# Residual linear layer with language-biased top-two gated low-rank experts

A Trainium2 kernel in raw Bass, and a series of changes to it. Each change is traced through the code, then its result is given.

The kernel splits 2048 tokens into 16 tiles of 128 and adds to x a base product and a gated low-rank expert term. Except in tile 0's first heads matmul, each float32 operand of a product is split into a rounded part and a remainder, and the tensor engine sums three products per chunk of 128 input columns into `base_ps` and `heads_ps`, which rotate over three slots. The scalar engine makes most of the rounded parts and the exponentials, gpsimd makes the remainders of x, and the vector engine handles weight remainders, top-two gates and the output sums. The sync engine issues most loads and all stores, while the scalar engine issues two early loads. Counting semaphores order everything, with hardware loops over groups of three tiles and unrolled code for the first and last tiles.

## The reference

~~~python
import numpy as np
import jax
import jax.numpy as jnp
def _softmax(x, axis=-1):
    return jax.nn.softmax(x, axis=axis)
def _gelu(x):
    return jax.nn.gelu(x, approximate=True)
def _silu(x):
    return jax.nn.silu(x)
def _sigmoid(x):
    return jax.nn.sigmoid(x)
def _layernorm(x, axis=-1, eps=1e-05):
    m = jnp.mean(x, axis=axis, keepdims=True)
    v = jnp.var(x, axis=axis, keepdims=True)
    return (x - m) / jnp.sqrt(v + eps)
def _scatter_add(tgt, idx, src, axis=0):
    return tgt.at[idx].add(src)
def _segment_sum(src, seg, n):
    return jax.ops.segment_sum(src, seg, n)
kernel_name = 'mk_cond_resid_d1_seqx_r8_9592f3'
def setup_inputs(seed: int=0):
    np.random.seed(seed)
    _w = jnp.asarray
    def _rec_inputs():
        import jax
        import jax.numpy as jnp
        _rk = jax.random.key(seed)
        x = -0.000125 + 0.9999 * jax.random.normal(jax.random.fold_in(_rk, 1), (64, 32, 512), jnp.float32)
        _lenS = 32 - jax.random.randint(jax.random.fold_in(_rk, 7), (64,), 0, max(1, 32 // 4) + 1, jnp.int32)
        _lenS2 = 32 - jax.random.randint(jax.random.fold_in(_rk, 8), (64,), 0, max(1, 32 // 4) + 1, jnp.int32)
        itok_B_0_7 = jax.random.randint(jax.random.fold_in(_rk, 11), (64,), 0, 8, jnp.int32)
        return (x, itok_B_0_7)
    x, itok_B_0_7 = _rec_inputs()
    def _L0_cond_setup():
        import jax, jax.numpy as jnp
        import numpy as np
        TOP_K = 2
        LANG_BIAS = 5.0
        SCALING = 32.0 / 16.0
        LANGUAGE_PAD_ID = -1
        key = jax.random.key(seed)
        ks = jax.random.split(key, 6)
        B, T, D, O, E, R = (4, 256, 512, 512, 8, 16)
        x = jax.random.normal(ks[0], (B, T, D), dtype=jnp.float32)
        language_ids = jax.random.randint(ks[1], (B,), 0, E).astype(jnp.int64)
        W = jax.random.normal(ks[2], (O, D), dtype=jnp.float32) * (1.0 / np.sqrt(D))
        Wr = jax.random.normal(ks[3], (E, D), dtype=jnp.float32) * (1.0 / np.sqrt(D))
        A = jax.random.normal(ks[4], (E, R, D), dtype=jnp.float32) * (1.0 / np.sqrt(D))
        Bm = jax.random.normal(ks[5], (O, R), dtype=jnp.float32) * 0.0
        Bm = jnp.broadcast_to(Bm, (E, O, R)) + jax.random.normal(ks[5], (E, O, R), dtype=jnp.float32) * 0.02
        return {'x': x, 'language_ids': language_ids, 'W': W, 'Wr': Wr, 'A': A, 'B': Bm}
    _L0_cond_all = _L0_cond_setup()
    _L0_cond_in = {k: v for k, v in _L0_cond_all.items() if k in ('W', 'Wr', 'A', 'B')}
    del _L0_cond_all
    return {'x': x, 'itok_B_0_7': itok_B_0_7, 'L0_cond_W': _L0_cond_in['W'], 'L0_cond_Wr': _L0_cond_in['Wr'], 'L0_cond_A': _L0_cond_in['A'], 'L0_cond_B': _L0_cond_in['B']}
def reference(x, itok_B_0_7, L0_cond_W, L0_cond_Wr, L0_cond_A, L0_cond_B):
    import jax
    import jax.numpy as jnp
    def _L0_cond_ref(x, language_ids, W, Wr, A, B):
        import jax, jax.numpy as jnp
        import numpy as np
        TOP_K = 2
        LANG_BIAS = 5.0
        SCALING = 32.0 / 16.0
        LANGUAGE_PAD_ID = -1
        base = jnp.einsum('btd,od->bto', x, W)
        E = Wr.shape[0]
        logits = jnp.einsum('btd,ed->bte', x.astype(jnp.float32), Wr.astype(jnp.float32))
        expert_targets = language_ids
        valid = expert_targets >= 0
        tgt = jnp.where(valid, expert_targets, 0)
        bias = jax.nn.one_hot(tgt, E, dtype=logits.dtype) * LANG_BIAS
        bias = jnp.where(valid[:, None], bias, 0.0)
        logits = logits + bias[:, None, :]
        topw, topi = jax.lax.top_k(logits, TOP_K)
        weights = jax.nn.softmax(topw, axis=-1)
        gates = jnp.sum(jax.nn.one_hot(topi, E, dtype=weights.dtype) * weights[..., None], axis=-2)
        gates = gates.astype(x.dtype)
        h = jnp.einsum('btd,erd->bter', x, A)
        lora_out = jnp.einsum('bter,bte,eor->bto', h, gates, B)
        return base + SCALING * lora_out
    x = x + _L0_cond_ref(x, itok_B_0_7, L0_cond_W, L0_cond_Wr, L0_cond_A, L0_cond_B)
    return x
_drawn_inputs = setup_inputs
def setup_inputs(seed=0):
    import zlib
    import numpy as np
    out = dict(_drawn_inputs(seed))
    spreads = {}
    factors = {'L0_cond_Wr': 5.002}
    for name, (base, spread) in spreads.items():
        noise = np.random.default_rng([zlib.crc32(name.encode()), seed]).standard_normal(out[name].shape)
        drawn = base * np.exp(spread * noise) if base else spread * noise
        out[name] = jnp.asarray(drawn.astype(out[name].dtype))
    for name, factor in factors.items():
        out[name] = (out[name] * factor).astype(out[name].dtype)
    return out
~~~

## The kernel

This version passes the check below.

~~~python
import concourse.bass as bass
from concourse import mybir
from contextlib import ExitStack
FP32 = mybir.dt.float32
FP32R = mybir.dt.float32r
BF16 = mybir.dt.bfloat16
I32 = mybir.dt.int32
U32 = mybir.dt.uint32
ALU = mybir.AluOpType
ACT = mybir.ActivationFunctionType
P = 128
SEQS, SEQ_LEN, D = 64, 32, 512
O = 512
E, R = 8, 16
TOKENS = SEQS * SEQ_LEN
TILES = TOKENS // P
KC = D // P
BANK = 512
ER = E * R
BASE = O // 2
REST = O - BASE
HEADS = REST + ER + E
SLOTS = 3
LANG_BIAS = 5.0
SCALING = 2.0
WARM_UP = 7
WIDTH = HEADS + BASE
FIRST = (0, 1)
FIRST_X = len(FIRST) * P
IDS = 4
GROUPS = 4
GROUPED = GROUPS * SLOTS
def cond_resid_program(nc: bass.Bass, first: bass.AP, xT: bass.AP, x: bass.AP,
                       b: bass.AP, out: bass.AP):
    ctx = ExitStack()
    with ctx:
        def sb(name, shape, dt=FP32):
            return ctx.enter_context(nc.sbuf_tensor(name, shape, dt))
        def ps(name):
            return ctx.enter_context(nc.psum_tensor(name, [P, BANK], FP32))
        def sem(name):
            return ctx.enter_context(nc.semaphore(name))
        first_sb = sb("first_sb", [P, KC, FIRST_X + IDS + WIDTH])
        xT_sb = sb("xT_sb", [P, TILES - len(FIRST), KC * P])
        x_sb = sb("x_sb", [P, TILES, D])
        out_sb = sb("out_sb", [P, TILES, O])
        w_hi = sb("w_hi", [P, KC, WIDTH], FP32R)
        w_lo = sb("w_lo", [P, KC, WIDTH], FP32R)
        b_sb = sb("b_sb", [ER, O])
        b_hi = sb("b_hi", [ER, O], FP32R)
        b_lo = sb("b_lo", [ER, O], FP32R)
        expert = sb("expert", [P, E], I32)
        bias = sb("bias", [P, E])
        ident = sb("ident", [P, P])
        x_hi = sb("x_hi", [P, SLOTS, KC * P], FP32R)
        x_lo = sb("x_lo", [P, SLOTS, KC * P], FP32R)
        gh = [sb(f"gh{s}", [P, ER]) for s in range(SLOTS)]
        ghT_hi = [sb(f"ghT_hi{s}", [ER, P], FP32R) for s in range(SLOTS)]
        ghT_lo = [sb(f"ghT_lo{s}", [ER, P], FP32R) for s in range(SLOTS)]
        logits = sb("logits", [P, E])
        top = sb("top", [P, E])
        top_at = sb("top_at", [P, E], U32)
        top_atf = sb("top_atf", [P, 2])
        e2 = sb("e2", [P, 1])
        den = sb("den", [P, 1])
        rden = sb("rden", [P, 1])
        second = sb("second", [P, E])
        gate = sb("gate", [P, E])
        base_ps = [ps(f"base_ps{s}") for s in range(SLOTS)]
        heads_ps = [ps(f"heads_ps{s}") for s in range(SLOTS)]
        ghT_ps = ps("ghT_ps")
        warm_ps = ps("warm_ps")
        x_landed = sem("x_landed")
        xT_third = sem("xT_third")
        xT_group = sem("xT_group")
        x_group = sem("x_group")
        xT_last = sem("xT_last")
        x_last = sem("x_last")
        wh_landed = sem("wh_landed")
        wb_landed = sem("wb_landed")
        wb1_landed = sem("wb1_landed")
        chunk_landed = [sem(f"chunk_landed{k}") for k in range(1, KC)]
        b_landed = sem("b_landed")
        out_stored = sem("out_stored")
        ident_zeroed = sem("ident_zeroed")
        ident_made = sem("ident_made")
        expert_made = sem("expert_made")
        bias_made = sem("bias_made")
        wh_hi_made = sem("wh_hi_made")
        w_hi_made = sem("w_hi_made")
        w_lo_made = sem("w_lo_made")
        b_hi_made = sem("b_hi_made")
        b_lo_made = sem("b_lo_made")
        chunk_hi_made = sem("chunk_hi_made")
        chunk_lo_made = sem("chunk_lo_made")
        x_hi_made = sem("x_hi_made")
        x_lo_made = sem("x_lo_made")
        heads_done = sem("heads_done")
        base_done = sem("base_done")
        logits_made = sem("logits_made")
        top_made = sem("top_made")
        top_at_made = sem("top_at_made")
        top_atf_made = sem("top_atf_made")
        e2_made = sem("e2_made")
        den_made = sem("den_made")
        rden_made = sem("rden_made")
        second_made = sem("second_made")
        gate_made = sem("gate_made")
        gh_made = sem("gh_made")
        transposed = sem("transposed")
        ghT_hi_made = sem("ghT_hi_made")
        ghT_lo_made = sem("ghT_lo_made")
        lora_heads_done = sem("lora_heads_done")
        lora_base_done = sem("lora_base_done")
        heads_read = sem("heads_read")
        out_made = sem("out_made")
        last_x_placed = sem("last_x_placed")
        heads_cols, base_cols, all_cols = slice(0, HEADS), slice(HEADS, WIDTH), slice(0, WIDTH)
        chunks = [slice(k * P, (k + 1) * P) for k in range(KC)]
        first_x = [first_sb[:, k, 0:FIRST_X].rearrange("p (t c) -> p t c", c=P) for k in range(KC)]
        ids_at = FIRST_X
        ids_sb = first_sb[:, 0, ids_at:ids_at + 1].bitcast(I32)
        w_sb = first_sb[:, :, FIRST_X + IDS:]
        w = first[:, :, FIRST_X + IDS:]
        block = ctx.enter_context(nc.Block())
        @block.sync
        def _(sp):
            def load(dst, src, t, n, landed):
                sp.dma_start(dst[:, bass.ds(t, n), :], src[:, bass.ds(t, n), :]).then_inc(landed, 16)
            def store(t, n):
                sp.dma_start(out[:, bass.ds(t, n), :], out_sb[:, bass.ds(t, n), :]).then_inc(out_stored, 16)
            def load_xT(t, n, landed):
                load(xT_sb, xT, t - len(FIRST), n, landed)
            sp.dma_start(first_sb[:, 0, 0:FIRST_X + IDS], first[:, 0, 0:FIRST_X + IDS]).then_inc(x_landed, 16)
            sp.dma_start(w_sb[:, 0, base_cols], w[:, 0, base_cols]).then_inc(wb_landed, 16)
            sp.dma_start(w_sb[:, 1, base_cols], w[:, 1, base_cols]).then_inc(wb1_landed, 16)
            for k in range(2, KC):
                sp.dma_start(first_sb[:, k, :], first[:, k, :]).then_inc(chunk_landed[k - 1], 16)
            load_xT(2, 1, xT_third)
            sp.dma_start(b_sb[:, :], b).then_inc(b_landed, 16)
            load_xT(3, SLOTS, xT_group)
            load(x_sb, x, 0, SLOTS, x_group)
            with sp.Fori(0, GROUPS - 2) as g:
                sp.wait_ge(xT_group, 16 * g + 16)
                sp.wait_ge(x_group, 16 * g + 16)
                load_xT(SLOTS * g + 3 + SLOTS, SLOTS, xT_group)
                load(x_sb, x, SLOTS * g + SLOTS, SLOTS, x_group)
            sp.wait_ge(x_group, 16 * (GROUPS - 1))
            load(x_sb, x, GROUPED - SLOTS, SLOTS, x_group)
            load_xT(GROUPED, TILES - GROUPED, xT_last)
            load(x_sb, x, GROUPED, TILES - GROUPED, x_last)
            with sp.Fori(0, GROUPS) as g:
                sp.wait_ge(out_made, SLOTS * g + SLOTS)
                store(SLOTS * g, SLOTS)
            for t in range(GROUPED, TILES - 2):
                sp.wait_ge(out_made, t + 1)
                store(t, 1)
            for t in range(TILES - 2, TILES):
                sp.wait_ge(heads_read, t + 1)
                sp.dma_start(out[:, t, BASE:O], out_sb[:, t, BASE:O]).then_inc(out_stored, 16)
                sp.wait_ge(out_made, t + 1)
                sp.dma_start(out[:, t, 0:BASE], out_sb[:, t, 0:BASE]).then_inc(out_stored, 16)
            sp.wait_ge(out_stored, 16 * (GROUPS + TILES - 2 - GROUPED + 4))
        @block.gpsimd
        def _(pool):
            nc.gpsimd.memset(ident[:, :], 0.0).then_inc(ident_zeroed, 1)
            nc.gpsimd.iota(expert[:, :], pattern=[[1, E]], base=0, channel_multiplier=0).then_inc(expert_made, 1)
            pool.wait_ge(ident_zeroed, 1)
            nc.gpsimd.affine_select(out=ident[:, :], in_=ident[:, :], compare_op=ALU.not_equal, fill=1.0, base=0,
                                    pattern=[[-1, P]], channel_multiplier=1).then_inc(ident_made, 1)
            def x_lower(t, s):
                pool.wait_ge(x_hi_made, t - 1)
                nc.gpsimd.tensor_tensor(x_lo[:, s, :], xT_sb[:, t - len(FIRST), :], x_hi[:, s, :].bitcast(FP32),
                                        ALU.subtract).then_inc(x_lo_made, 1)
            def chunk_lower(k, tiles):
                nc.gpsimd.tensor_tensor(x_lo[:, tiles, chunks[k]], first_x[k][:, tiles, :],
                                        x_hi[:, tiles, chunks[k]].bitcast(FP32), ALU.subtract).then_inc(chunk_lo_made, 1)
            for k in range(KC):
                pool.wait_ge(chunk_hi_made, k + 1)
                if k == 1:
                    chunk_lower(k, slice(0, 1))
                    chunk_lower(k, slice(1, 2))
                else:
                    chunk_lower(k, slice(0, 2))
            pool.wait_ge(b_lo_made, 1)
            x_lower(2, 2)
            with pool.Fori(0, GROUPS) as g:
                for j in range(3, 3 + SLOTS):
                    x_lower(SLOTS * g + j, j % SLOTS)
            for t in range(3 + GROUPED, TILES):
                x_lower(t, t % SLOTS)
        @block.scalar
        def _(act):
            def chunk_upper(k):
                nc.scalar.activation(x_hi[:, 0:2, chunks[k]], first_x[k], ACT.Copy).then_inc(chunk_hi_made, 1)
            def w_upper(k, cols):
                nc.scalar.activation(w_hi[:, k, cols], w_sb[:, k, cols], ACT.Copy).then_inc(w_hi_made, 1)
            def x_upper(t, s, landed, count):
                act.wait_ge(landed, count)
                if not (isinstance(t, int) and t < SLOTS):
                    act.wait_ge(base_done, t - SLOTS + 1)
                nc.scalar.activation(x_hi[:, s, :], xT_sb[:, t - len(FIRST), :], ACT.Copy).then_inc(x_hi_made, 1)
            def ghT_upper(t, s, src=ghT_ps):
                act.wait_ge(transposed, t + 1)
                nc.scalar.activation(ghT_hi[s][:, :], src[:, 0:P], ACT.Copy).then_inc(ghT_hi_made, 1)
            def exponential(t):
                act.wait_ge(top_made, t + 1)
                nc.scalar.activation(e2[:, :], top[:, 0:1], ACT.Exp, scale=-1.0,
                                     bias=top[:, 1:2]).then_inc(e2_made, 1)
            act.dma_start(w_sb[:, 0, heads_cols], w[:, 0, heads_cols]).then_inc(wh_landed, 16)
            act.dma_start(first_sb[:, 1, 0:FIRST_X + IDS + HEADS],
                          first[:, 1, 0:FIRST_X + IDS + HEADS]).then_inc(chunk_landed[0], 16)
            act.wait_ge(x_landed, 16)
            chunk_upper(0)
            act.wait_ge(wb_landed, 16)
            w_upper(0, base_cols)
            for k in range(1, KC):
                act.wait_ge(chunk_landed[k - 1], 16)
                chunk_upper(k)
                if k == 1:
                    act.wait_ge(wb1_landed, 16)
                    w_upper(k, base_cols)
                else:
                    w_upper(k, all_cols)
            x_upper(2, 2, xT_third, 16)
            act.wait_ge(b_landed, 16)
            nc.scalar.activation(b_hi[:, :], b_sb[:, :], ACT.Copy).then_inc(b_hi_made, 1)
            exponential(0)
            def step(t, j, landed, count):
                x_upper(t + 1, (j + 1) % SLOTS, landed, count)
                ghT_upper(t - 1, (j - 1) % SLOTS)
                exponential(t)
            exponential(1)
            ghT_upper(0, 0)
            with act.Fori(0, GROUPS - 1) as g:
                for j in range(2, 2 + SLOTS):
                    step(SLOTS * g + j, j, xT_group, 16 * g + 16)
            for t in range(GROUPED - 1, TILES - 1):
                step(t, t, xT_last, 16)
            last = TILES - 1
            act.wait_ge(x_last, 16)
            act.wait_ge(out_made, last - SLOTS + 1)
            nc.scalar.activation(base_ps[last % SLOTS][:, 0:BASE], x_sb[:, last, 0:BASE],
                                 ACT.Copy).then_inc(last_x_placed, 1)
            exponential(last)
            ghT_upper(last - 1, (last - 1) % SLOTS)
            ghT_upper(last, last % SLOTS, warm_ps)
        @block.vector
        def _(dve):
            def ghT_lower(t, s, src=ghT_ps):
                dve.wait_ge(ghT_hi_made, t + 1)
                nc.vector.tensor_tensor(ghT_lo[s][:, :], src[:, 0:P], ghT_hi[s][:, :].bitcast(FP32),
                                        ALU.subtract).then_inc(ghT_lo_made, 1)
            def best_two(t, s):
                dve.wait_ge(heads_done, t + 1)
                nc.vector.tensor_tensor(logits[:, :], heads_ps[s][:, HEADS - E:HEADS], bias[:, :],
                                        ALU.add).then_inc(logits_made, 1)
                dve.wait_ge(bias_made, 1)
                dve.wait_ge(logits_made, t + 1)
                nc.vector.max(top[:, :], logits[:, :]).then_inc(top_made, 1)
                dve.wait_ge(bias_made, 1)
                dve.wait_ge(top_made, t + 1)
                nc.vector.max_index(top_at[:, :], top[:, :], logits[:, :]).then_inc(top_at_made, 1)
                dve.wait_ge(top_at_made, t + 1)
                nc.vector.tensor_copy(top_atf[:, :], top_at[:, 0:2]).then_inc(top_atf_made, 1)
                dve.wait_ge(e2_made, t + 1)
                nc.vector.tensor_scalar(den[:, :], e2[:, :], 1.0, 1.0 / SCALING, ALU.add, ALU.mult).then_inc(den_made, 1)
            def gates(t):
                dve.wait_ge(top_atf_made, t + 1)
                nc.vector.tensor_scalar(second[:, :], expert[:, :], top_atf[:, 1:2], e2[:, :],
                                        ALU.is_equal, ALU.mult).then_inc(second_made, 1)
                dve.wait_ge(den_made, t + 1)
                nc.vector.reciprocal(rden[:, :], den[:, :]).then_inc(rden_made, 1)
                dve.wait_ge(second_made, t + 1)
                nc.vector.scalar_tensor_tensor(gate[:, :], expert[:, :], top_atf[:, 0:1], second[:, :],
                                               ALU.is_equal, ALU.add).then_inc(gate_made, 1)
            def gated(t, s):
                dve.wait_ge(rden_made, t + 1)
                dve.wait_ge(gate_made, t + 1)
                nc.vector.scalar_tensor_tensor(
                    gh[s][:, :].rearrange("p (e r) -> p e r", r=R),
                    heads_ps[s][:, REST:REST + ER].rearrange("p (e r) -> p e r", r=R), rden[:, :],
                    gate[:, :].rearrange("p (e a) -> p e a", a=1).to_broadcast([P, E, R]),
                    ALU.mult, ALU.mult).then_inc(gh_made, 1)
            def out_rest(t, s, landed, count):
                dve.wait_ge(lora_heads_done, t + 1)
                dve.wait_ge(landed, count)
                nc.vector.tensor_tensor(out_sb[:, t, BASE:O], heads_ps[s][:, 0:REST], x_sb[:, t, BASE:O],
                                        ALU.add).then_inc(heads_read, 1)
            def out_base(t, s):
                dve.wait_ge(lora_base_done, t + 1)
                nc.vector.tensor_tensor(out_sb[:, t, 0:BASE], base_ps[s][:, 0:BASE], x_sb[:, t, 0:BASE],
                                        ALU.add).then_inc(out_made, 1)
            def step(t, j, landed, count):
                s, before = j % SLOTS, (j - 1) % SLOTS
                ghT_lower(t - 1, before)
                best_two(t, s)
                gates(t)
                gated(t, s)
                out_rest(t - 1, before, landed, count)
                out_base(t - 1, before)
            def w_lower(k, cols):
                nc.vector.tensor_tensor(w_lo[:, k, cols], w_sb[:, k, cols], w_hi[:, k, cols].bitcast(FP32),
                                        ALU.subtract).then_inc(w_lo_made, 1)
            def heads_upper(k):
                nc.vector.tensor_copy(w_hi[:, k, heads_cols], w_sb[:, k, heads_cols]).then_inc(wh_hi_made, 1)
            dve.wait_ge(wh_landed, 16)
            heads_upper(0)
            dve.wait_ge(wh_hi_made, 1)
            w_lower(0, heads_cols)
            dve.wait_ge(w_hi_made, 1)
            w_lower(0, base_cols)
            dve.wait_ge(expert_made, 1)
            dve.wait_ge(x_landed, 16)
            nc.vector.tensor_scalar(bias[:, :], expert[:, :], ids_sb, LANG_BIAS, ALU.is_equal,
                                    ALU.mult).then_inc(bias_made, 1)
            dve.wait_ge(chunk_landed[0], 16)
            heads_upper(1)
            dve.wait_ge(wh_hi_made, 2)
            w_lower(1, heads_cols)
            dve.wait_ge(w_hi_made, 2)
            w_lower(1, base_cols)
            for k in range(2, KC):
                dve.wait_ge(w_hi_made, k + 1)
                w_lower(k, heads_cols)
                w_lower(k, base_cols)
            dve.wait_ge(b_hi_made, 1)
            nc.vector.tensor_tensor(b_lo[:, :], b_sb[:, :], b_hi[:, :].bitcast(FP32),
                                    ALU.subtract).then_inc(b_lo_made, 1)
            best_two(0, 0)
            gates(0)
            gated(0, 0)
            best_two(1, 1)
            ghT_lower(0, 0)
            gates(1)
            gated(1, 1)
            out_rest(0, 0, x_group, 16)
            out_base(0, 0)
            step(2, 2, x_group, 16)
            step(3, 3, x_group, 16)
            with dve.Fori(1, GROUPS) as g:
                for j in range(1, 1 + SLOTS):
                    step(SLOTS * g + j, j, x_group, 16 * g + 16)
            for t in range(GROUPED + 1, TILES - 2):
                step(t, t, x_last, 16)
            t0, t1, t2 = range(TILES - 3, TILES)
            s0, s1, s2 = t0 % SLOTS, t1 % SLOTS, t2 % SLOTS
            ghT_lower(t0, s0)
            best_two(t1, s1)
            gates(t1)
            gated(t1, s1)
            out_rest(t0, s0, x_last, 16)
            out_base(t0, s0)
            best_two(t2, s2)
            ghT_lower(t1, s1)
            gates(t2)
            gated(t2, s2)
            out_rest(t1, s1, x_last, 16)
            out_base(t1, s1)
            ghT_lower(t2, s2, warm_ps)
            out_rest(t2, s2, x_last, 16)
            dve.wait_ge(lora_base_done, t2 + 1)
            nc.vector.tensor_copy(out_sb[:, t2, 0:BASE], base_ps[s2][:, 0:BASE]).then_inc(out_made, 1)
        @block.tensor
        def _(pe):
            def product(dst, s, cols, k, n, last_n=2):
                xs = x_lo if n == 2 else x_hi
                ws = w_lo if n == 1 else w_hi
                return nc.tensor.matmul(dst, xs[:, s, chunks[k]], ws[:, k, cols],
                                        start=(k == 0 and n == 0), stop=(k == KC - 1 and n == last_n))
            def heads_product(s, k, n, last_n=2):
                return product(heads_ps[s][:, 0:HEADS], s, heads_cols, k, n, last_n)
            def base_product(s, k, n):
                return product(base_ps[s][:, 0:BASE], s, base_cols, k, n)
            def heads(s, ks):
                for k in ks:
                    for n in range(3):
                        last = heads_product(s, k, n)
                return last
            def base(s, ks):
                for k in ks:
                    for n in range(3):
                        last = base_product(s, k, n)
                return last
            def base_onto_x(s, ks):
                for k in ks:
                    for n in range(3):
                        last = nc.tensor.matmul(base_ps[s][:, 0:BASE], (x_lo if n == 2 else x_hi)[:, s, chunks[k]],
                                                (w_lo if n == 1 else w_hi)[:, k, base_cols], start=False,
                                                stop=(k == KC - 1 and n == 2), skip_group_check=True)
                return last
            def transpose(t, s, dst=ghT_ps):
                pe.wait_ge(gh_made, t + 1)
                nc.tensor.transpose(dst[:, 0:P], gh[s][:, :], ident[:, :]).then_inc(transposed, 1)
            def lora(t, s, heads_done_only=False):
                halves = ((heads_ps[s][:, 0:REST], slice(BASE, O), lora_heads_done),
                          (base_ps[s][:, 0:BASE], slice(0, BASE), lora_base_done))
                pe.wait_ge(ghT_hi_made, t + 1)
                for bs in (b_hi, b_lo):
                    for dst, cols, _ in halves:
                        nc.tensor.matmul(dst, ghT_hi[s][:, :], bs[:, cols], start=False, stop=False,
                                         skip_group_check=True)
                pe.wait_ge(ghT_lo_made, t + 1)
                for dst, cols, done in halves:
                    last = nc.tensor.matmul(dst, ghT_lo[s][:, :], b_hi[:, cols], start=False, stop=True,
                                            skip_group_check=True)
                    if done is lora_heads_done or not heads_done_only:
                        last.then_inc(done, 1)
            def tile_ready(t):
                pe.wait_ge(x_hi_made, t - 1)
                pe.wait_ge(x_lo_made, t - 1)
                if not (isinstance(t, int) and t < SLOTS):
                    pe.wait_ge(out_made, t - SLOTS + 1)
            def step(t, j):
                s, before = j % SLOTS, (j - 1) % SLOTS
                tile_ready(t)
                heads(s, (0, 1, 2))
                transpose(t - 1, before)
                heads(s, (3,)).then_inc(heads_done, 1)
                base(s, (0, 1, 2))
                lora(t - 1, before)
                base(s, (3,)).then_inc(base_done, 1)
            ones = nc.const_aps.tensor(1.0, [P, P], BF16)
            ones_moving = nc.const_aps.tensor(1.0, [P, BANK], BF16)
            def warm(times):
                for _ in range(times):
                    nc.tensor.matmul(warm_ps[:, :], ones, ones_moving, start=True, stop=True)
            warm(WARM_UP)
            pe.wait_ge(x_landed, 16)
            pe.wait_ge(wh_landed, 16)
            nc.tensor.matmul(heads_ps[0][:, 0:HEADS], first_x[0][:, 0, :], w_sb[:, 0, heads_cols],
                             start=True, stop=False)
            pe.wait_ge(chunk_hi_made, 1)
            pe.wait_ge(wh_hi_made, 1)
            heads_product(1, 0, 0)
            pe.wait_ge(w_hi_made, 1)
            for t in FIRST:
                base_product(t, 0, 0)
            pe.wait_ge(chunk_lo_made, 1)
            for t in FIRST:
                base_product(t, 0, 2)
            heads_product(1, 0, 2)
            pe.wait_ge(w_lo_made, 1)
            heads_product(1, 0, 1)
            pe.wait_ge(w_lo_made, 2)
            for t in FIRST:
                base_product(t, 0, 1)
            for k in range(1, KC):
                pe.wait_ge(chunk_hi_made, k + 1)
                if k == 1:
                    pe.wait_ge(wh_hi_made, 2)
                else:
                    pe.wait_ge(w_hi_made, k + 1)
                for t in FIRST:
                    heads_product(t, k, 0)
                if k == 1:
                    pe.wait_ge(w_hi_made, 2)
                for t in FIRST:
                    base_product(t, k, 0)
                if k == 1:
                    for t in FIRST:
                        pe.wait_ge(chunk_lo_made, t + 2)
                        heads_product(t, 1, 2)
                        base_product(t, 1, 2)
                else:
                    pe.wait_ge(chunk_lo_made, k + 2)
                    for t in FIRST:
                        heads_product(t, k, 2, last_n=1)
                    if k < KC - 1:
                        for t in FIRST:
                            base_product(t, k, 2)
                pe.wait_ge(w_lo_made, 2 * k + 1)
                for t in FIRST:
                    last = heads_product(t, k, 1, last_n=1)
                    if k == KC - 1:
                        last.then_inc(heads_done, 1)
                pe.wait_ge(w_lo_made, 2 * k + 2)
                for t in FIRST:
                    base_product(t, k, 1)
                    if k == KC - 1:
                        base_product(t, k, 2).then_inc(base_done, 1)
            pe.wait_ge(x_hi_made, 1)
            for k in range(KC):
                for n in range(2):
                    heads_product(2, k, n)
            pe.wait_ge(x_lo_made, 1)
            heads_product(2, 0, 2)
            pe.wait_ge(ident_made, 1)
            transpose(0, 0)
            for k in range(1, KC):
                last = heads_product(2, k, 2)
            last.then_inc(heads_done, 1)
            base(2, (0, 1))
            pe.wait_ge(b_lo_made, 1)
            lora(0, 0)
            transpose(1, 1)
            base(2, (2, 3)).then_inc(base_done, 1)
            lora(1, 1)
            step(3, 3)
            with pe.Fori(0, GROUPS - 1) as g:
                for j in range(4, 4 + SLOTS):
                    step(SLOTS * g + j, j)
            for t in range(GROUPED + 1, TILES - 2):
                step(t, t)
            t0, t1, t2 = range(TILES - 3, TILES)
            s0, s1, s2 = t0 % SLOTS, t1 % SLOTS, t2 % SLOTS
            tile_ready(t1)
            heads(s1, (0, 1, 2))
            transpose(t0, s0)
            heads(s1, (3,)).then_inc(heads_done, 1)
            tile_ready(t2)
            heads(s2, (0, 1))
            lora(t0, s0)
            heads(s2, (2, 3)).then_inc(heads_done, 1)
            transpose(t1, s1)
            base(s1, range(KC)).then_inc(base_done, 1)
            pe.wait_ge(last_x_placed, 1)
            base_onto_x(s2, (0,))
            lora(t1, s1)
            transpose(t2, s2, warm_ps)
            base_onto_x(s2, (1, 2))
            lora(t2, s2, heads_done_only=True)
            base_onto_x(s2, (3,)).then_inc(lora_base_done, 1)
def kernel(x, itok_B_0_7, L0_cond_W, L0_cond_Wr, L0_cond_A, L0_cond_B):
    import numpy as np
    import concourse.bacc as bacc
    from concourse.bass_utils import run_bass_kernel_spmd
    x, W, Wr, A, B = (np.asarray(a) for a in (x, L0_cond_W, L0_cond_Wr, L0_cond_A, L0_cond_B))
    tokens = x.reshape(P, TILES, KC, P)
    weights = np.concatenate([W[BASE:], A.reshape(ER, D), Wr, W[:BASE]]).reshape(WIDTH, KC, P).transpose(2, 1, 0)
    xT = tokens.transpose(3, 1, 2, 0)
    ahead = len(FIRST)
    first_x = xT[:, :ahead].transpose(0, 2, 1, 3).reshape(P, KC, FIRST_X)
    ids = np.asarray(itok_B_0_7).astype(np.int32).reshape(SEQS).repeat(P // SEQS).view(np.float32)
    ids = np.broadcast_to(ids.reshape(P, 1, 1), (P, KC, IDS))
    arrays = {
        "in_first": np.concatenate([first_x, ids, weights], axis=2),
        "in_xT": np.ascontiguousarray(xT[:, ahead:]).reshape(P, TILES - ahead, KC * P),
        "in_x": np.ascontiguousarray(tokens).reshape(P, TILES, D),
        "in_b": np.ascontiguousarray(B.transpose(0, 2, 1)).reshape(ER, O),
    }
    nc = bacc.Bacc("TRN2", target_bir_lowering=False, num_devices=1)
    args = [nc.dram_tensor(name, a.shape, mybir.dt.from_np(a.dtype), kind="ExternalInput").ap()
            for name, a in arrays.items()]
    args.append(nc.dram_tensor("out", (P, TILES, O), FP32, kind="ExternalOutput").ap())
    cond_resid_program(nc, *args)
    r = run_bass_kernel_spmd(nc, [arrays], core_ids=[0])
    return r.results[0]["out"].reshape(SEQS, SEQ_LEN, O)
~~~

## The check

Each version is built for the chip and then run in the instruction-level simulator with its race detector on. The run must end, and the outputs must be finite and agree with the reference within bounds. A version can fail by a data race (a PSUM bank conflict among them), a semaphore race, a deadlock, NaN or inf, wrong values, a read of memory that it has not written, or a refusal by the build. The simulator fills memory that was never written with NaN and refuses most reads of bytes that still belong to an earlier tile.

## Change 1, to the kernel above

~~~diff
--- before.py
+++ after.py
@@ -44,8 +44,8 @@
         xT_sb = sb("xT_sb", [P, TILES - len(FIRST), KC * P])
         x_sb = sb("x_sb", [P, TILES, D])
         out_sb = sb("out_sb", [P, TILES, O])
-        w_hi = sb("w_hi", [P, KC, WIDTH], FP32R)
-        w_lo = sb("w_lo", [P, KC, WIDTH], FP32R)
+        w_parts = sb("w_parts", [P, KC, 2, WIDTH], FP32R)
+        w_hi, w_lo = w_parts[:, :, 0, :], w_parts[:, :, 1, :]
         b_sb = sb("b_sb", [ER, O])
         b_hi = sb("b_hi", [ER, O], FP32R)
         b_lo = sb("b_lo", [ER, O], FP32R)
@@ -114,6 +114,7 @@
         lora_base_done = sem("lora_base_done")
         heads_read = sem("heads_read")
         out_made = sem("out_made")
+        low_added = sem("low_added")
         last_x_placed = sem("last_x_placed")
         heads_cols, base_cols, all_cols = slice(0, HEADS), slice(HEADS, WIDTH), slice(0, WIDTH)
         chunks = [slice(k * P, (k + 1) * P) for k in range(KC)]
@@ -291,14 +292,29 @@
                 dve.wait_ge(lora_base_done, t + 1)
                 nc.vector.tensor_tensor(out_sb[:, t, 0:BASE], base_ps[s][:, 0:BASE], x_sb[:, t, 0:BASE],
                                         ALU.add).then_inc(out_made, 1)
-            def step(t, j, landed, count):
+            def low_onto_x(t, s, landed, count):
+                dve.wait_ge(base_done, t + 1)
+                dve.wait_ge(landed, count)
+                nc.vector.tensor_tensor(out_sb[:, t, 0:BASE], base_ps[s][:, BASE:2 * BASE], x_sb[:, t, 0:BASE],
+                                        ALU.add).then_inc(low_added, 1)
+            def out_base_apart(t, s):
+                dve.wait_ge(low_added, t - len(FIRST) + 1)
+                dve.wait_ge(lora_base_done, t + 1)
+                nc.vector.tensor_tensor(out_sb[:, t, 0:BASE], base_ps[s][:, 0:BASE], out_sb[:, t, 0:BASE],
+                                        ALU.add).then_inc(out_made, 1)
+            def step(t, j, landed, count, first=False):
                 s, before = j % SLOTS, (j - 1) % SLOTS
                 ghT_lower(t - 1, before)
                 best_two(t, s)
                 gates(t)
                 gated(t, s)
-                out_rest(t - 1, before, landed, count)
-                out_base(t - 1, before)
+                if first:
+                    out_rest(t - 1, before, landed, count)
+                    out_base(t - 1, before)
+                else:
+                    low_onto_x(t - 1, before, landed, count)
+                    out_rest(t - 1, before, landed, count)
+                    out_base_apart(t - 1, before)
             def w_lower(k, cols):
                 nc.vector.tensor_tensor(w_lo[:, k, cols], w_sb[:, k, cols], w_hi[:, k, cols].bitcast(FP32),
                                         ALU.subtract).then_inc(w_lo_made, 1)
@@ -336,7 +352,7 @@
             gated(1, 1)
             out_rest(0, 0, x_group, 16)
             out_base(0, 0)
-            step(2, 2, x_group, 16)
+            step(2, 2, x_group, 16, first=True)
             step(3, 3, x_group, 16)
             with dve.Fori(1, GROUPS) as g:
                 for j in range(1, 1 + SLOTS):
@@ -349,8 +365,9 @@
             best_two(t1, s1)
             gates(t1)
             gated(t1, s1)
+            low_onto_x(t0, s0, x_last, 16)
             out_rest(t0, s0, x_last, 16)
-            out_base(t0, s0)
+            out_base_apart(t0, s0)
             best_two(t2, s2)
             ghT_lower(t1, s1)
             gates(t2)
@@ -363,15 +380,16 @@
             nc.vector.tensor_copy(out_sb[:, t2, 0:BASE], base_ps[s2][:, 0:BASE]).then_inc(out_made, 1)
         @block.tensor
         def _(pe):
-            def product(dst, s, cols, k, n, last_n=2):
+            def product(dst, s, cols, k, n, last_n=2, first_n=0):
                 xs = x_lo if n == 2 else x_hi
                 ws = w_lo if n == 1 else w_hi
                 return nc.tensor.matmul(dst, xs[:, s, chunks[k]], ws[:, k, cols],
-                                        start=(k == 0 and n == 0), stop=(k == KC - 1 and n == last_n))
+                                        start=(k == 0 and n == first_n), stop=(k == KC - 1 and n == last_n),
+                                        skip_group_check=first_n == 2)
             def heads_product(s, k, n, last_n=2):
                 return product(heads_ps[s][:, 0:HEADS], s, heads_cols, k, n, last_n)
-            def base_product(s, k, n):
-                return product(base_ps[s][:, 0:BASE], s, base_cols, k, n)
+            def base_product(s, k, n, first_n=0):
+                return product(base_ps[s][:, 0:BASE], s, base_cols, k, n, first_n=first_n)
             def heads(s, ks):
                 for k in ks:
                     for n in range(3):
@@ -381,6 +399,13 @@
                 for k in ks:
                     for n in range(3):
                         last = base_product(s, k, n)
+                return last
+            def base_apart(s, ks):
+                for k in ks:
+                    base_product(s, k, 2, first_n=2)
+                    last = nc.tensor.matmul(
+                        base_ps[s][:, 0:2 * BASE].rearrange("p (a n) -> p a n", n=BASE), x_hi[:, s, chunks[k]],
+                        w_parts[:, k, :, base_cols], start=False, stop=(k == KC - 1), skip_group_check=True)
                 return last
             def base_onto_x(s, ks):
                 for k in ks:
@@ -417,9 +442,9 @@
                 heads(s, (0, 1, 2))
                 transpose(t - 1, before)
                 heads(s, (3,)).then_inc(heads_done, 1)
-                base(s, (0, 1, 2))
+                base_apart(s, (0, 1, 2))
                 lora(t - 1, before)
-                base(s, (3,)).then_inc(base_done, 1)
+                base_apart(s, (3,)).then_inc(base_done, 1)
             ones = nc.const_aps.tensor(1.0, [P, P], BF16)
             ones_moving = nc.const_aps.tensor(1.0, [P, BANK], BF16)
             def warm(times):
@@ -490,11 +515,11 @@
             for k in range(1, KC):
                 last = heads_product(2, k, 2)
             last.then_inc(heads_done, 1)
-            base(2, (0, 1))
+            base_apart(2, (0, 1))
             pe.wait_ge(b_lo_made, 1)
             lora(0, 0)
             transpose(1, 1)
-            base(2, (2, 3)).then_inc(base_done, 1)
+            base_apart(2, (2, 3)).then_inc(base_done, 1)
             lora(1, 1)
             step(3, 3)
             with pe.Fori(0, GROUPS - 1) as g:
~~~

The change packs `w_hi` and `w_lo` into `w_parts` and, for tiles 2 to 13, sums the low weight product in the right half of `base_ps`, which `low_onto_x` adds to x. Two things are to be checked: whether the `start` product in `base_apart` makes both halves begin afresh, and whether the read in `low_onto_x` is safe beside the writes of `lora` to that bank.

In `base_apart` the first product has `k` 0 and `n` 2, so `start=(k == 0 and n == first_n)` is true. It writes columns 0 to 255 of `base_ps[s]` on 128 partitions. The Trainium skill's page "PSUM — Partial Sum Buffer" says that such a matmul clears the written bits of the whole 2 KiB bank on those quadrants, and that two engines in one bank and quadrant at once collide, whatever their columns. Columns 256 to 511 are thus cleared too, the 512-column matmul overwrites them, and both halves begin afresh.

`low_onto_x` first runs in `step(3, 3, x_group, 16)`. It reads columns 256 to 511 of `base_ps[2]` once `base_done` is 3, which `base_apart(2, (2, 3))` raises. The tensor engine later issues `lora(2, 2)` into columns 0 to 255 of that bank, waiting only for `ghT_hi_made` and `ghT_lo_made` at 3. `ghT_lower(2, 2)` raises the latter ahead of `low_onto_x`. The vector engine's other wait on the tensor engine there, `heads_done` at 4, is met by a matmul issued before `lora(2, 2)`. The read and the matmuls up to the one raising `lora_base_done` are unordered in one bank.

Verdict: it fails with a data race.

Result: the version failed with a data race.

~~~text
PsumBankConflict: PSUM bank conflict (core 0): DVE READ(base_ps2) and the earlier PE WRITE(base_ps2) both use PSUM bank 2, partitions 0-31, and nothing orders them: the earlier instruction is PE instruction #112 and engine DVE is only synchronized with PE instructions through #100. Two engines may not access one 2048-byte PSUM bank within the same 32-partition quadrant at the same time, reads included and whether or not their bytes overlap (here partitions 0-127 on PE and 0-127 on DVE): the bank is one single-ported RAM per partition and the hardware does not arbitrate. On trn2 the NEFF runs to completion and NRT reports TRAINIUM_NC_ERROR_TYPE_PSUM_COLLISION (NRT_EXEC_COMPLETED_WITH_ERR, code 1004), a colliding read can return corrupted data and a colliding Activation or DVE write is mostly dropped; measured for every pairing of a PE write, an Activation read or write and a DVE read or write in one block, clean across quadrants and across banks. Order the two with a semaphore wait, or put them on different banks. (neuron-cc's scheduler fences such pairs, in a pass concourse does not run; Tile serializes the accesses to each PSUM bank.)
[cut]
~~~

## Change 2, to the kernel above

~~~diff
--- before.py
+++ after.py
@@ -23,7 +23,7 @@
 SLOTS = 3
 LANG_BIAS = 5.0
 SCALING = 2.0
-WARM_UP = 7
+WARM_UP = 9
 WIDTH = HEADS + BASE
 FIRST = (0, 1)
 FIRST_X = len(FIRST) * P
@@ -78,7 +78,6 @@
         x_last = sem("x_last")
         wh_landed = sem("wh_landed")
         wb_landed = sem("wb_landed")
-        wb1_landed = sem("wb1_landed")
         chunk_landed = [sem(f"chunk_landed{k}") for k in range(1, KC)]
         b_landed = sem("b_landed")
         out_stored = sem("out_stored")
@@ -115,6 +114,7 @@
         heads_read = sem("heads_read")
         out_made = sem("out_made")
         last_x_placed = sem("last_x_placed")
+        last_right_made = sem("last_right_made")
         heads_cols, base_cols, all_cols = slice(0, HEADS), slice(HEADS, WIDTH), slice(0, WIDTH)
         chunks = [slice(k * P, (k + 1) * P) for k in range(KC)]
         first_x = [first_sb[:, k, 0:FIRST_X].rearrange("p (t c) -> p t c", c=P) for k in range(KC)]
@@ -133,7 +133,6 @@
                 load(xT_sb, xT, t - len(FIRST), n, landed)
             sp.dma_start(first_sb[:, 0, 0:FIRST_X + IDS], first[:, 0, 0:FIRST_X + IDS]).then_inc(x_landed, 16)
             sp.dma_start(w_sb[:, 0, base_cols], w[:, 0, base_cols]).then_inc(wb_landed, 16)
-            sp.dma_start(w_sb[:, 1, base_cols], w[:, 1, base_cols]).then_inc(wb1_landed, 16)
             for k in range(2, KC):
                 sp.dma_start(first_sb[:, k, :], first[:, k, :]).then_inc(chunk_landed[k - 1], 16)
             load_xT(2, 1, xT_third)
@@ -208,8 +207,7 @@
                 nc.scalar.activation(e2[:, :], top[:, 0:1], ACT.Exp, scale=-1.0,
                                      bias=top[:, 1:2]).then_inc(e2_made, 1)
             act.dma_start(w_sb[:, 0, heads_cols], w[:, 0, heads_cols]).then_inc(wh_landed, 16)
-            act.dma_start(first_sb[:, 1, 0:FIRST_X + IDS + HEADS],
-                          first[:, 1, 0:FIRST_X + IDS + HEADS]).then_inc(chunk_landed[0], 16)
+            act.dma_start(first_sb[:, 1, :], first[:, 1, :]).then_inc(chunk_landed[0], 16)
             act.wait_ge(x_landed, 16)
             chunk_upper(0)
             act.wait_ge(wb_landed, 16)
@@ -217,11 +215,7 @@
             for k in range(1, KC):
                 act.wait_ge(chunk_landed[k - 1], 16)
                 chunk_upper(k)
-                if k == 1:
-                    act.wait_ge(wb1_landed, 16)
-                    w_upper(k, base_cols)
-                else:
-                    w_upper(k, all_cols)
+                w_upper(k, base_cols if k == 1 else all_cols)
             x_upper(2, 2, xT_third, 16)
             act.wait_ge(b_landed, 16)
             nc.scalar.activation(b_hi[:, :], b_sb[:, :], ACT.Copy).then_inc(b_hi_made, 1)
@@ -426,22 +420,20 @@
                 for _ in range(times):
                     nc.tensor.matmul(warm_ps[:, :], ones, ones_moving, start=True, stop=True)
             warm(WARM_UP)
-            pe.wait_ge(x_landed, 16)
-            pe.wait_ge(wh_landed, 16)
-            nc.tensor.matmul(heads_ps[0][:, 0:HEADS], first_x[0][:, 0, :], w_sb[:, 0, heads_cols],
-                             start=True, stop=False)
             pe.wait_ge(chunk_hi_made, 1)
             pe.wait_ge(wh_hi_made, 1)
-            heads_product(1, 0, 0)
+            for t in FIRST:
+                heads_product(t, 0, 0)
             pe.wait_ge(w_hi_made, 1)
             for t in FIRST:
                 base_product(t, 0, 0)
             pe.wait_ge(chunk_lo_made, 1)
             for t in FIRST:
+                heads_product(t, 0, 2)
                 base_product(t, 0, 2)
-            heads_product(1, 0, 2)
             pe.wait_ge(w_lo_made, 1)
-            heads_product(1, 0, 1)
+            for t in FIRST:
+                heads_product(t, 0, 1)
             pe.wait_ge(w_lo_made, 2)
             for t in FIRST:
                 base_product(t, 0, 1)
~~~

The change loads chunk 1 in one transfer, drops `wb1_landed`, replaces tile 0's full-precision first matmul with three split products, adds two warm-up matmuls and declares `last_right_made`. Two things are to be checked: whether `chunk_landed[0]` covers every column of chunk 1 that is read after it, and whether each chunk 0 product into `heads_ps[0]` follows the waits for both its operands.

Chunk 1's row of `first_sb` has 256 + 4 + 648 = 908 columns, and `act.dma_start(first_sb[:, 1, :], first[:, 1, :])` fills all of them before `chunk_landed[0]` is 16. The scalar engine waits for that 16 before `chunk_upper(1)` and `w_upper(1, base_cols)`. The vector engine waits for it before `heads_upper(1)` and both `w_lower` calls of chunk 1. Gpsimd reads `first_x[1]` after `chunk_hi_made` is 2, which `chunk_upper(1)` raises behind the same wait. Every reader is covered, and no wait on `wb1_landed` remains.

For chunk 0, `heads_product(t, 0, 0)` follows `chunk_hi_made` at 1, which covers `x_hi` for both tiles, and `wh_hi_made` at 1, raised by `heads_upper(0)`. The products with `n` 2 follow `chunk_lo_made` at 1, where `chunk_lower(0, slice(0, 2))` wrote both tiles. Those with `n` 1 follow `w_lo_made` at 1, which is `w_lower(0, heads_cols)`. The product with `n` 0 carries `start`, so each bank begins once and sums the three terms. The extra warm-up matmuls write only `warm_ps`, and the unused semaphore is awaited by nothing.

Verdict: it passes the check.

Result: the version passed the check.

## Change 3, to the kernel above

~~~diff
--- before.py
+++ after.py
@@ -217,11 +217,7 @@
             for k in range(1, KC):
                 act.wait_ge(chunk_landed[k - 1], 16)
                 chunk_upper(k)
-                if k == 1:
-                    act.wait_ge(wb1_landed, 16)
-                    w_upper(k, base_cols)
-                else:
-                    w_upper(k, all_cols)
+                w_upper(k, base_cols if k == 1 else all_cols)
             x_upper(2, 2, xT_third, 16)
             act.wait_ge(b_landed, 16)
             nc.scalar.activation(b_hi[:, :], b_sb[:, :], ACT.Copy).then_inc(b_hi_made, 1)
~~~

The change removes the scalar engine's wait on `wb1_landed` before it rounds chunk 1's base columns into `w_hi`. Two things are to be checked: whether the waits left before `w_upper(1, base_cols)` cover the transfer that fills those columns of `w_sb`, and whether the read of the same columns in `w_lower(1, base_cols)` is ordered after that transfer.

Chunk 1 arrives in two transfers. The scalar engine's own load covers columns 0 to 651 of `first_sb[:, 1]`, that is 256 + 4 + 392, and raises `chunk_landed[0]`. The base columns, 652 to 907, come by `sp.dma_start(w_sb[:, 1, base_cols], w[:, 1, base_cols])`, which raises only `wb1_landed`. Before `w_upper(1, base_cols)` the scalar engine has waited for `x_landed`, `wb_landed` and `chunk_landed[0]`, each at 16. The first two belong to earlier transfers of chunk 0, and the third to a transfer on a different queue. None reports the base columns of chunk 1, so the activation can read `first_sb` while that transfer is still writing it.

The vector engine reaches `w_lower(1, base_cols)` after `chunk_landed[0]` at 16 and `w_hi_made` at 2. The second increment of `w_hi_made` comes from that same activation, which knows nothing of the transfer. No wait on `wb1_landed` remains on any engine, so this read is unordered as well. It stands behind the activation, so the scalar engine's read is the race met first.

Verdict: it fails with a data race.

Result: the version failed with a data race.

~~~text
RaceCondition: Single-core race (core 0)
READ(first_sb) without proper synchronization with prior op WRITE(first_sb) that updates wb1_landed to 16, but this READ only waited on wb1_landed >= 0. The prior op is SDMA packets on HWDGE queue of SP (qSPDynamicHW) engines 0,1,2,3,4,5,6,7,8,9,10,11,12,13,14,15 (#2 on engine 0).
Prior Instruction I-54 :  SP DMACopy out=[dt.float32@first_sb_set+1560:[[3632, 128], [1, 256]]] in=[dt.float32@in_first_set+1560:[[3632, 128], [1, 256]]] queue=qSPDynamicHW mode=Copy oob_is_err=True cce_op=AluOpType.bypass single_packet=False ant_dge_precooked=True  update:S[wb1_landed]+=16
Current Instruction I-203 : ACT Activation out=[dt.float32r@w_hi_set+1040:[[2592, 128], [1, 256]]] in=[dt.float32@first_sb_set+1560:[[3632, 128], [1, 256]], 0, 1, 0] func=ActivationFunctionType.Copy  update:S[w_hi_made]++1
~~~

## Change 4, on top of change 2

~~~diff
--- before.py
+++ after.py
@@ -114,7 +114,6 @@
         heads_read = sem("heads_read")
         out_made = sem("out_made")
         last_x_placed = sem("last_x_placed")
-        last_right_made = sem("last_right_made")
         heads_cols, base_cols, all_cols = slice(0, HEADS), slice(HEADS, WIDTH), slice(0, WIDTH)
         chunks = [slice(k * P, (k + 1) * P) for k in range(KC)]
         first_x = [first_sb[:, k, 0:FIRST_X].rearrange("p (t c) -> p t c", c=P) for k in range(KC)]
@@ -231,14 +230,9 @@
                     step(SLOTS * g + j, j, xT_group, 16 * g + 16)
             for t in range(GROUPED - 1, TILES - 1):
                 step(t, t, xT_last, 16)
-            last = TILES - 1
-            act.wait_ge(x_last, 16)
-            act.wait_ge(out_made, last - SLOTS + 1)
-            nc.scalar.activation(base_ps[last % SLOTS][:, 0:BASE], x_sb[:, last, 0:BASE],
-                                 ACT.Copy).then_inc(last_x_placed, 1)
-            exponential(last)
-            ghT_upper(last - 1, (last - 1) % SLOTS)
-            ghT_upper(last, last % SLOTS, warm_ps)
+            exponential(TILES - 1)
+            ghT_upper(TILES - 2, (TILES - 2) % SLOTS)
+            ghT_upper(TILES - 1, (TILES - 1) % SLOTS, warm_ps)
         @block.vector
         def _(dve):
             def ghT_lower(t, s, src=ghT_ps):
@@ -353,8 +347,7 @@
             out_base(t1, s1)
             ghT_lower(t2, s2, warm_ps)
             out_rest(t2, s2, x_last, 16)
-            dve.wait_ge(lora_base_done, t2 + 1)
-            nc.vector.tensor_copy(out_sb[:, t2, 0:BASE], base_ps[s2][:, 0:BASE]).then_inc(out_made, 1)
+            out_base(t2, s2)
         @block.tensor
         def _(pe):
             def product(dst, s, cols, k, n, last_n=2):
@@ -375,13 +368,6 @@
                 for k in ks:
                     for n in range(3):
                         last = base_product(s, k, n)
-                return last
-            def base_onto_x(s, ks):
-                for k in ks:
-                    for n in range(3):
-                        last = nc.tensor.matmul(base_ps[s][:, 0:BASE], (x_lo if n == 2 else x_hi)[:, s, chunks[k]],
-                                                (w_lo if n == 1 else w_hi)[:, k, base_cols], start=False,
-                                                stop=(k == KC - 1 and n == 2), skip_group_check=True)
                 return last
             def transpose(t, s, dst=ghT_ps):
                 pe.wait_ge(gh_made, t + 1)
@@ -506,13 +492,12 @@
             heads(s2, (2, 3)).then_inc(heads_done, 1)
             transpose(t1, s1)
             base(s1, range(KC)).then_inc(base_done, 1)
-            pe.wait_ge(last_x_placed, 1)
-            base_onto_x(s2, (0,))
+            base(s2, (0,))
             lora(t1, s1)
             transpose(t2, s2, warm_ps)
-            base_onto_x(s2, (1, 2))
+            base(s2, (1, 2))
             lora(t2, s2, heads_done_only=True)
-            base_onto_x(s2, (3,)).then_inc(lora_base_done, 1)
+            base(s2, (3,)).then_inc(lora_base_done, 1)
 def kernel(x, itok_B_0_7, L0_cond_W, L0_cond_Wr, L0_cond_A, L0_cond_B):
     import numpy as np
     import concourse.bacc as bacc
~~~

The change stops placing x in `base_ps` for the last tile, builds its base product with `base`, and adds x through `out_base`. Two things are to be checked: whether the last `base` products may still accumulate in `base_ps[s2]` after `lora` has issued its `stop=True` matmul there, and whether tile 12's sum has been read from that bank before `base` starts it anew.

For tile 15, `s2` is 0, and `base(s2, (0,))` opens the bank with `start` at `k` 0, `n` 0. Then `lora(t2, s2, heads_done_only=True)` adds to the same columns with `start=False`, its last matmul carrying `stop=True`. The Trainium skill's page "PSUM — Partial Sum Buffer" says the stop flag leaves the written bits set until the next start there. The products of `base(s2, (3,))` have `k` 3, hence no `start`, and add onto the sum. Their last matmul raises `lora_base_done` to 16, as `lora` skips that increment. `out_base(t2, s2)` waits for 16, and adds x after `out_rest` has waited for `x_last`.

Tile 12 also used slot 0. `tile_ready(t2)` waits for `out_made` at 15 - 3 + 1 = 13, and the thirteenth increment comes from `out_base` of tile 12, the read of that bank. It stands before every product of tile 15, so the start clears a sum already taken. The wait on `last_x_placed` is gone together with the activation that raised it, so nothing is left waiting.

Verdict: it passes the check.

Result: the version passed the check.

## Change 5, to the kernel above

~~~diff
--- before.py
+++ after.py
@@ -86,6 +86,9 @@
         ident_made = sem("ident_made")
         expert_made = sem("expert_made")
         bias_made = sem("bias_made")
+        wb0_hi_made = sem("wb0_hi_made")
+        w0_lo_made = sem("w0_lo_made")
+        wh0_lo_made = sem("wh0_lo_made")
         wh_hi_made = sem("wh_hi_made")
         w_hi_made = sem("w_hi_made")
         w_lo_made = sem("w_lo_made")
@@ -212,8 +215,6 @@
                           first[:, 1, 0:FIRST_X + IDS + HEADS]).then_inc(chunk_landed[0], 16)
             act.wait_ge(x_landed, 16)
             chunk_upper(0)
-            act.wait_ge(wb_landed, 16)
-            w_upper(0, base_cols)
             for k in range(1, KC):
                 act.wait_ge(chunk_landed[k - 1], 16)
                 chunk_upper(k)
@@ -304,24 +305,27 @@
                                         ALU.subtract).then_inc(w_lo_made, 1)
             def heads_upper(k):
                 nc.vector.tensor_copy(w_hi[:, k, heads_cols], w_sb[:, k, heads_cols]).then_inc(wh_hi_made, 1)
-            dve.wait_ge(wh_landed, 16)
-            heads_upper(0)
-            dve.wait_ge(wh_hi_made, 1)
-            w_lower(0, heads_cols)
-            dve.wait_ge(w_hi_made, 1)
-            w_lower(0, base_cols)
+            dve.wait_ge(wb_landed, 16)
+            nc.vector.tensor_copy(w_hi[:, 0, base_cols], w_sb[:, 0, base_cols]).then_inc(wb0_hi_made, 1)
+            dve.wait_ge(wb0_hi_made, 1)
+            nc.vector.tensor_tensor(w_lo[:, 0, base_cols], w_sb[:, 0, base_cols], w_hi[:, 0, base_cols].bitcast(FP32),
+                                    ALU.subtract).then_inc(w0_lo_made, 1)
             dve.wait_ge(expert_made, 1)
             dve.wait_ge(x_landed, 16)
             nc.vector.tensor_scalar(bias[:, :], expert[:, :], ids_sb, LANG_BIAS, ALU.is_equal,
                                     ALU.mult).then_inc(bias_made, 1)
             dve.wait_ge(chunk_landed[0], 16)
             heads_upper(1)
+            dve.wait_ge(wh_hi_made, 1)
+            w_lower(1, heads_cols)
+            dve.wait_ge(w_hi_made, 1)
+            w_lower(1, base_cols)
+            heads_upper(0)
             dve.wait_ge(wh_hi_made, 2)
-            w_lower(1, heads_cols)
-            dve.wait_ge(w_hi_made, 2)
-            w_lower(1, base_cols)
+            nc.vector.tensor_tensor(w_lo[:, 0, heads_cols], w_sb[:, 0, heads_cols],
+                                    w_hi[:, 0, heads_cols].bitcast(FP32), ALU.subtract).then_inc(wh0_lo_made, 1)
             for k in range(2, KC):
-                dve.wait_ge(w_hi_made, k + 1)
+                dve.wait_ge(w_hi_made, k)
                 w_lower(k, heads_cols)
                 w_lower(k, base_cols)
             dve.wait_ge(b_hi_made, 1)
@@ -428,33 +432,29 @@
             warm(WARM_UP)
             pe.wait_ge(x_landed, 16)
             pe.wait_ge(wh_landed, 16)
-            nc.tensor.matmul(heads_ps[0][:, 0:HEADS], first_x[0][:, 0, :], w_sb[:, 0, heads_cols],
-                             start=True, stop=False)
+            for t in FIRST:
+                nc.tensor.matmul(heads_ps[t][:, 0:HEADS], first_x[0][:, t, :], w_sb[:, 0, heads_cols],
+                                 start=True, stop=False)
             pe.wait_ge(chunk_hi_made, 1)
-            pe.wait_ge(wh_hi_made, 1)
-            heads_product(1, 0, 0)
-            pe.wait_ge(w_hi_made, 1)
+            pe.wait_ge(wb0_hi_made, 1)
             for t in FIRST:
                 base_product(t, 0, 0)
             pe.wait_ge(chunk_lo_made, 1)
             for t in FIRST:
                 base_product(t, 0, 2)
-            heads_product(1, 0, 2)
-            pe.wait_ge(w_lo_made, 1)
-            heads_product(1, 0, 1)
-            pe.wait_ge(w_lo_made, 2)
+            pe.wait_ge(w0_lo_made, 1)
             for t in FIRST:
                 base_product(t, 0, 1)
             for k in range(1, KC):
                 pe.wait_ge(chunk_hi_made, k + 1)
                 if k == 1:
-                    pe.wait_ge(wh_hi_made, 2)
+                    pe.wait_ge(wh_hi_made, 1)
                 else:
-                    pe.wait_ge(w_hi_made, k + 1)
+                    pe.wait_ge(w_hi_made, k)
                 for t in FIRST:
                     heads_product(t, k, 0)
                 if k == 1:
-                    pe.wait_ge(w_hi_made, 2)
+                    pe.wait_ge(w_hi_made, 1)
                 for t in FIRST:
                     base_product(t, k, 0)
                 if k == 1:
@@ -469,12 +469,12 @@
                     if k < KC - 1:
                         for t in FIRST:
                             base_product(t, k, 2)
-                pe.wait_ge(w_lo_made, 2 * k + 1)
+                pe.wait_ge(w_lo_made, 2 * k - 1)
                 for t in FIRST:
                     last = heads_product(t, k, 1, last_n=1)
                     if k == KC - 1:
                         last.then_inc(heads_done, 1)
-                pe.wait_ge(w_lo_made, 2 * k + 2)
+                pe.wait_ge(w_lo_made, 2 * k)
                 for t in FIRST:
                     base_product(t, k, 1)
                     if k == KC - 1:
~~~

The change computes chunk 0's heads for both first tiles from unsplit operands, moves the rounding of chunk 0's base weights to the vector engine, gives chunk 0's parts new semaphores, and renumbers waits. Two things are to be checked: whether `heads_upper(0)` reads `w_sb` only after the transfer signalled by `wh_landed`, and whether tile 2's heads products follow the writes of chunk 0's heads columns in `w_hi` and `w_lo`.

The vector engine reaches `heads_upper(0)` without waiting for `wh_landed`, but after `dve.wait_ge(chunk_landed[0], 16)`. The scalar engine issues both transfers on one queue, `w_sb[:, 0, heads_cols]` first. Each has 128 partitions as its slowest dimension and so uses all 16 DMA engines. The Trainium skill's page "DMA: Bandwidth & Descriptors" says that an engine consumes ring descriptors in order and that its semaphore increment lands only after all its earlier writes. Sixteen increments of `chunk_landed[0]` therefore stand behind the earlier load's data, and the read is ordered.

Tile 2 reads chunk 0's heads columns without a wait on `wh0_lo_made`. Before that, however, the tensor engine passes `pe.wait_ge(w_lo_made, 2 * k)` with `k` 3, a count of 6. `w_lower` runs twice for each of chunks 1, 2 and 3, so the sixth increment is `w_lower(3, base_cols)`. On the vector engine's strict FIFO queue that comes four operations after the subtraction into `w_lo[:, 0, heads_cols]`, which itself waited for `heads_upper(0)` through `wh_hi_made` at 2. Both writes precede tile 2's products.

Verdict: it passes the check.

Result: the version passed the check.
